# A change to a kernel

A Trainium2 kernel in raw Bass. Each change is traced through the code before it is run; then its result is given, and at the end why.

## The inputs

From the reference program:

~~~python
kernel_name = 'mk_xattn_seq_d2_seqx_r4_90d7a9'
~~~

The reference program's inputs, by name, type and shape:

~~~text
x: float32 [4, 512, 256]
ctx_768: float32 [4, 64, 192]
L0_xattn_ln1_w: float32 [256]
L0_xattn_ln1_b: float32 [256]
L0_xattn_ln2_w: float32 [192]
L0_xattn_ln2_b: float32 [192]
L0_xattn_ln3_w: float32 [256]
L0_xattn_ln3_b: float32 [256]
L0_xattn_Wq: float32 [256, 256]
L0_xattn_Wkv: float32 [192, 512]
L0_xattn_Wproj: float32 [256, 256]
L0_xattn_bproj: float32 [256]
L0_xattn_W1: float32 [256, 1024]
L0_xattn_b1: float32 [1024]
L0_xattn_W2: float32 [1024, 256]
L0_xattn_b2: float32 [256]
L1_xattn_ln1_g: float32 [256]
L1_xattn_ln1_b: float32 [256]
L1_xattn_ln2_g: float32 [256]
L1_xattn_ln2_b: float32 [256]
L1_xattn_ln3_g: float32 [256]
L1_xattn_ln3_b: float32 [256]
L1_xattn_q1_w: float32 [256, 256]
L1_xattn_k1_w: float32 [256, 256]
L1_xattn_v1_w: float32 [256, 256]
L1_xattn_o1_w: float32 [256, 256]
L1_xattn_o1_b: float32 [256]
L1_xattn_q2_w: float32 [256, 256]
L1_xattn_k2_w: float32 [256, 192]
L1_xattn_v2_w: float32 [256, 192]
L1_xattn_o2_w: float32 [256, 256]
L1_xattn_o2_b: float32 [256]
L1_xattn_ff1_w: float32 [2048, 256]
L1_xattn_ff1_b: float32 [2048]
L1_xattn_ff2_w: float32 [256, 1024]
L1_xattn_ff2_b: float32 [256]
~~~

## The kernel

This version passes the check below. Parts that the changes do not touch are left out, as marked.

~~~python
from contextlib import ExitStack
import concourse.bass as bass
from concourse import mybir
F32 = mybir.dt.float32
F32R = mybir.dt.float32r
ACT = mybir.ActivationFunctionType
ALU = mybir.AluOpType
AX = mybir.AxisListType
B, R, D, C, NK = 4, 512, 256, 192, 64
H, HD = 16, 16
T, F = R // 128, D // 128
CK = C // 2
HID = 4 * D
M = HID // 128
EPS = 1e-5
SCALE = float(HD) ** -0.5
LEVELS = 255.0
MAGIC = 1.5 * 2.0 ** 23
VW = 32
VS = HD + 1
VN = H * VS + VW - VS
W0 = {"kv": (2, 2 * D), "q": (2, D), "proj": (2, D), "w1": (2, HID), "w2": (M, D)}
W1 = {"q1": (2, D), "k1": (2, D), "v1": (2, D), "o1": (2, D), "k2": (2, D), "v2": (2, D), "q2": (2, D),
      "o2": (2, D), "ff1": (2, 2 * HID), "ff2": (M, D)}
QN = list(W1)
def offsets(widths):
    at, out = 0, {}
    for name, (tiles, n) in widths.items():
        out[name] = at
        at += tiles * n
    return out, at
# ... lines 32 to 34 left out
VEC = {"a1_g": 2, "a1_b": 2, "a2_g": 2, "a2_b": 2, "a3_g": 2, "a3_b": 2, "b1_g": 2, "b1_b": 2, "b2_g": 2,
       "b2_b": 2, "b3_g": 2, "b3_b": 2, "mlp0_b": M, "ff1_b": 2 * M}
OFFV, NV = {}, 0
# ... lines 38 to 40 left out
ROWS = ["bproj", "b2", "o1_b", "o2_b", "ff2_b"]
BIAS_AFTER = {"a1": "bproj", "a3": "b2", "b1": "o1_b", "b2": "o2_b", "b3": "ff2_b"}
LN_OF = {"xa": "a1", "sa": "b1", "xb": "b2"}
PROJ = {"xa": "proj", "sa": "o1", "xb": "o2"}
COST = {"load": (0, 0, 0, 4), "ctxz": (0, 1.2, 0, 3), "ctx": (0.3, 0.5, 1.4, 2.5), "ctxk": (2.0, 0.4, 0.6, 2.5),
        "ctxr": (0, 0, 0, 2), "ln": (0, 2.9, 0, 5.0), "lt": (0.9, 1.2, 2.4, 3.5), "q": (1.7, 1.3, 1.1, 2.8),
        "k": (1.7, 1.2, 1.0, 2.8), "v": (1.7, 0, 1.1, 1.8), "qr": (0, 0, 0, 5), "kr": (0, 0, 0, 5),
        "max:sa": (0.86, 2.45, 0, 0), "max:x": (1.7, 1.2, 0, 0), "neg": (0.45, 0.6, 0.5, 2.0),
        "negr": (0, 0, 0, 5.5), "exp:sa": (0.86, 0, 1.95, 0), "exp:x": (0.43, 0, 0.95, 0),
        "val:sa": (0.94, 0, 0, 0), "val:x": (0.94, 0, 0, 0), "out1": (1.8, 2.1, 0, 3.2), "out2": (0.9, 1.2, 1.0, 2.6),
        "out3": (1.7, 1.3, 0, 2.6), "mlp0": (1.3, 0.6, 1.0, 0), "down0": (1.3, 0, 0, 0), "mlp1": (1.7, 1.2, 1.0, 0),
        "down1": (0.9, 0, 0, 0), "store0": (0, 0, 0, 4), "store1": (0, 0, 0, 4), "stats": (0, 1.2, 0, 3),
        "statsff": (0, 8, 0, 9), "scalars": (0, 2, 0, 8), "round": (0, 0, 0, 6), "raw": (0, 0, 0, 6), "ones": (0, 0, 0, 2)}
SLACK = 2.0
def cost(st):
    name, *rest = st.split(":")
    if name in ("max", "exp", "val"):
        name += ":sa" if rest[0] == "sa" else ":x"
    return COST[name]
def attention_steps(inst):
    if inst == "sa":
        units = [f"{qd}:{kt}" for qd in range(4) for kt in range(T)]
        out = [f"max:sa:{h}" for h in range(8)] + ["neg:sa:0", "max:sa:8", "negr:sa:0"]
        out += [f"max:sa:{h}" for h in range(9, 12)]
        maxima = [f"max:sa:{h}" for h in range(12, H)]
        lead = 4
    else:
        units = [f"{qd}:0" for qd in range(4)]
        out = [f"max:{inst}:{t}" for t in range(T)] + [f"neg:{inst}:0", f"negr:{inst}:0"]
        maxima, lead = [], 0
    for i, u in enumerate(units):
        out.append(f"exp:{inst}:{u}")
        if i:
            out.append(f"val:{inst}:{units[i - 1]}")
        if i < lead:
            out.append(maxima[i])
        if lead and i == lead - 1:
            out.append("neg:sa:1")
        if lead and i == lead:
            out.append("negr:sa:1")
    return out + [f"val:{inst}:{units[-1]}"]
def thread(par):
    out = []
    turns = [(0, par), (0, par + 2), (1, par), (1, par + 2)]
    for n, (layer, b) in enumerate(turns):
        att = ["xa"] if layer == 0 else ["sa", "xb"]
        steps = [f"load:{layer}"]
        if n == 0:
            steps += ["ctxz", "ctx:xa", "ctxk:xa", "ctxr:xa"]
        for inst in att:
            a = LN_OF[inst]
            steps += [f"ln:{a}", f"lt:{a}"]
            if inst == "sa":
                steps += ["q:sa", "k:sa", "qr:sa", "v:sa", "kr:sa"]
            else:
                steps += [f"q:{inst}", f"qr:{inst}"]
            steps += attention_steps(inst) + [f"out1:{inst}", f"out2:{inst}", f"out3:{inst}"]
        a = "a3" if layer == 0 else "b3"
        steps += [f"ln:{a}", f"lt:{a}"]
        ahead = {}
        if n < 3:
            nl, nb = turns[n + 1]
            x_ = "xa" if nl == 0 else "xb"
            ahead = {0: ("ctxz", nb), 2: (f"ctx:{x_}", nb), 3: (f"ctxk:{x_}", nb), 5: (f"ctxr:{x_}", nb)}
            if nl:
                del ahead[0]
        steps = [(st, b) for st in steps]
        for m in range(M):
            steps.append((f"mlp{layer}:{m}", b))
            if m:
                steps.append((f"down{layer}:{m - 1}", b))
            if m in ahead:
                steps.append(ahead[m])
        steps += [(f"down{layer}:{M - 1}", b), (f"store{layer}", b)]
        out += steps
        if (layer, b) == (0, 3):
            out.insert(out.index(("out3:xa", 3)) + 1, ("ones", 0))
            out.append(("ones", 2))
        if (layer, b) == (0, 1):
            out.insert(out.index(("exp:xa:0:0", 1)), ("ones", 1))
    return out
QSMALL = 8
def order():
    quant = [("raw", 0)] + [("stats", i) for i in range(QSMALL)] + [("scalars", 0)]
    quant += [("round", i) for i in range(QSMALL)]
    quant += [("raw", 1), ("stats", 8), ("stats", 9), ("scalars", 1), ("round", 8), ("round", 9)]
    threads = [thread(0), thread(1), quant]
    needs = {("kr:sa", 0): ("ones", 0), ("raw", 1): (f"down0:{M - 1}", 3), ("q:sa", 0): ("round", QSMALL - 1),
             ("ctxk:xb", 0): ("round", QSMALL - 1), ("mlp1:0", 0): ("round", 9), ("ctxz", 2): ("ctxz", 1),
             ("raw", 0): ("ctxk:xa", 1)}
    def lock(st):
        take, give = [], []
        if st in ("exp:xa:0:0", "exp:sa:0:0", "exp:xb:0:0", "mlp0:0", "mlp1:0"):
            take.append("act")
        if st in ("out1:xa", "out1:sa", "out1:xb", f"down0:{M - 1}", f"down1:{M - 1}"):
            give.append("act")
        return take, give
    at, ready, held, done_, out = [0, 0, 0], [0.0, 6.0, 20.0], {}, set(), []
    pe = dve = act = 0.0
    while any(at[i] < len(threads[i]) for i in range(3)):
        best = None
        for i in range(3):
            if at[i] == len(threads[i]):
                continue
            st = threads[i][at[i]]
            if needs.get(st, st) not in done_ and st in needs:
                continue
            if any(held.get(x_, i) != i for x_ in lock(st[0])[0]):
                continue
            c = cost(st[0])
            start = max(ready[i], pe) if c[0] else ready[i]
            if best is None or start < best[0]:
                best = (start, i, st, c)
        start, i, st, c = best
        at[i] += 1
        out.append(st)
        done_.add(st)
        take, give = lock(st[0])
        for x_ in take:
            held[x_] = i
        for x_ in give:
            del held[x_]
        if c[0]:
            pe = start + c[0]
        if c[1]:
            dve = max(dve, start) + c[1]
        if c[2]:
            act = max(act, start) + c[2]
        ready[i] = start + max(c[0], c[3])
        slack = 0 if c[3] else SLACK
        if c[1]:
            ready[i] = max(ready[i], dve - slack)
        if c[2]:
            ready[i] = max(ready[i], act - slack)
    return out
ORDER = order()
def heads(h):
    return h // 8 * 4 + h % 8 // 2, h % 2
def bank_uses():
    plan, count, turn = {}, [0] * 8, {"long": 0, "short": 0}
    def use(key, kind="short"):
        first, n = (0, 2) if kind == "long" else (2, 6)
        k = first + turn[kind] % n
        turn[kind] += 1
        plan[key] = (k, count[k])
        count[k] += 1
    for st, b in ORDER:
# ... lines 188 to 221 left out
def prob_units():
    units, at = {}, 0
    for st, b in ORDER:
        if st.startswith("exp"):
            _, inst, qd, kt = st.split(":")
            n = 4 if inst == "sa" else 2
            units[(st, b)] = (at, n, inst != "sa" or int(kt) == T - 1)
            at += n
    return units
def program(nc, x, ctx_in, w0_in, w1_in, vec_in, rows_in, out):
    plan = bank_uses()
    units = prob_units()
    NP = 8
# ... lines 235 to 242 left out
    def sb(name, shape, dt, at=None):
        size = 4
        for n in shape[1:]:
            size *= n
        size = (size + 31) // 32 * 32
        if at is None:
            at = top[0]
            top[0] += size
        return nc.alloc_sbuf_tensor_at(name, shape, dt, offset=at), at + size
    def new(name, shape, dt=F32):
        return sb(name, shape, dt)[0]
# ... lines 254 to 265 left out
    qk_parts = new("qk_parts", [128, 2, 2, R], F32R)
    lo_at = top[0]
    ctx_lo = new("ctx_lo", [CK, 2, 128], F32R)
    ctx_full, _ = sb("ctx_full", [CK, 2, 128], F32, lo_at)
    q_stack = [new(f"q_stack{i}", [128, H // 2, R], F32R) for i in range(2)]
# ... lines 271 to 278 left out
    kc_parts = new("kc_parts", [128, 2, 2 * NK], F32R)
# ... lines 280 to 284 left out
    negmax = [new(f"negmax{i}", [128, T, H]) for i in range(2)]
    rsum = new("rsum", [128, H])
    NQ = len(QN)
    ext = new("ext", [128, 2 * NQ])
    allext = new("allext", [128, 2 * NQ])
    qs = new("qs", [128, 8, NQ])
    qhi = new("qhi", [128, NQ], F32R)
    prods = new("prods", [128, 4])
# ... lines 293 to 297 left out
    hid_lo, _ = sb("hid_lo", [128, 2, R], F32R, at)
# ... lines 299 to 303 left out
    wn_a, _ = sb("wn_a", [128, SPLIT1], F32R, raw_at)
    vx = [new("vx0", [128, T, VN])]
    k_stack, _ = sb("k_stack0", [128, H // 2, R], F32R, top[0])
    k_stack = [k_stack, k_stack1]
    whl = {"att": [new(f"w_att_{p_}", [128, SPLIT0], F32R) for p_ in ("hi", "lo")]}
    raw1b, _ = sb("raw1b", [128, N1 - SPLIT1], F32, top[0])
# ... lines 310 to 312 left out
    raw0, _ = sb("raw0", [128, N0], F32, arena)
    scr = {}
    for inst in ("xa", "sa", "xb"):
        for b in range(B):
            scr["q", inst, b] = nc.dram_tensor(f"q_{inst}{b}", (D, 3, R), F32, kind="Internal").ap()
            scr["k", inst, b] = nc.dram_tensor(f"k_{inst}{b}", (D, 3, R if inst == "sa" else NK), F32,
                                               kind="Internal").ap()
            scr["n", inst, b] = nc.dram_tensor(f"n_{inst}{b}", (H, 2, R), F32, kind="Internal").ap()
    mid = nc.dram_tensor("mid", (B, R, D), F32, kind="Internal").ap()
    assert top[0] <= 229376, top[0]
    with ExitStack() as stack:
        psum = stack.enter_context(nc.psum_tensor("banks", [128, 8, 512], F32))
        sems = {}
        def S(name):
            if name not in sems:
                sems[name] = stack.enter_context(nc.semaphore(name.replace(":", "_")))
            return sems[name]
        full = [S(f"bank_full{k}") for k in range(8)]
        free = [S(f"bank_free{k}") for k in range(8)]
        def bank(key):
            return psum[:, plan[key][0], :]
        def claim(pe, key):
            k, before = plan[key]
            if before:
                pe.wait_ge(free[k], before)
            return psum[:, k, :]
        def filled(eng, key):
            k, before = plan[key]
            eng.wait_ge(full[k], before + 1)
            return psum[:, k, :]
        def drained(eng, key):
            k, before = plan[key]
            eng.wait_ge(free[k], before + 1)
        def done(key):
            return full[plan[key][0]]
        def release(key):
            return free[plan[key][0]]
        def nth(b, per, j=0):
            return b * per + j + 1
        def weights(name, kt, a, n, rows_=128):
            if name in W0:
                o = OFF0[name] + kt * W0[name][1] + a
                pair, o = (whl["att"], o) if o < SPLIT0 else (whl["mlp"], o - SPLIT0)
                return tuple(p_[0:rows_, o:o + n] for p_ in pair)
            o = OFF1[name] + kt * W1[name][1] + a
            t_, o = (wn_a, o) if o < SPLIT1 else (wn_b, o - SPLIT1)
            return (t_[0:rows_, o:o + n],)
        def split_to(name, part):
            o, m_ = OFF0[name], W0[name][0] * W0[name][1]
            pair, o = (whl["att"], o) if o < SPLIT0 else (whl["mlp"], o - SPLIT0)
            return pair[part][:, o:o + m_]
        def raw1_of(i):
            o, m_ = OFF1[QN[i]], W1[QN[i]][0] * W1[QN[i]][1]
            if o < SPLIT1:
                return raw1a[:, o:o + m_], wn_a[:, o:o + m_]
            return raw1b[:, o - SPLIT1:o - SPLIT1 + m_], wn_b[:, o - SPLIT1:o - SPLIT1 + m_]
        def passes(xp, wp):
            return [(xp[0], wp[0]), (xp[1], wp[0])] + ([(xp[0], wp[1])] if len(wp) == 2 else [])
        def delta(name, parts=128):
            i = QN.index(name)
            return qs[0:parts, 0, i:i + 1]
        def col(name, i, parts=128):
            o = OFFV[name] + i
            return vec[0:parts, o:o + 1]
        def stack_of(inst, b):
            return k_stack[b % 2] if inst == "sa" else kc_stack[b % 2]
        def index_of(*names):
            found = [s_ for s_ in ORDER if s_[0] in names or s_[0].split(":")[0] in names]
            return found, {s_: i for i, s_ in enumerate(found)}
        qk_list, qk_index = index_of("q", "k")
        ctx_list, ctx_index = index_of("ctx")
        z_list, z_index = index_of("ctxz")
        mlp_list, mlp_index = index_of("mlp0", "mlp1")
        neg_list, neg_index = index_of("neg")
        out_list, out_index = index_of("out1")
        ln_index = {}
        for inst in ("a1", "a3", "b1", "b2", "b3"):
            for i, s_ in enumerate(index_of(f"ln:{inst}")[0]):
                ln_index[inst, s_[1]] = i
        q_seen, q_prev, neg_total = {}, {}, {}
        for par_ in range(2):
            qs_ = [s_ for s_ in qk_list if s_[0][:2] == "q:" and s_[1] % 2 == par_]
            for i, (st, b) in enumerate(qs_):
                inst = st.split(":")[1]
                q_seen[inst, b] = i + 1
                q_prev[inst, b] = (qs_[i - 1][0].split(":")[1], qs_[i - 1][1]) if i else None
            for i, (st, b) in enumerate(s_ for s_ in neg_list if s_[1] % 2 == par_):
                neg_total[st.split(":")[1], b] = 16 * 2 * (i + 1)
        q_scaled = {"q:sa": 0, "q:xb": 1}
        def last_use(eng, inst, b):
            filled(eng, ("pv", inst, b, 3))
        def kc_user(b, inst):
            turns = [("xa", b % 2), ("xa", b % 2 + 2), ("xb", b % 2), ("xb", b % 2 + 2)]
            i = turns.index((inst, b))
            return turns[i - 1] if i else None
        def kc_count(inst, b):
            return (0 if inst == "xa" else 2) + b // 2 + 1
        block = stack.enter_context(nc.Block())
        @block.sync
        def _(sp):
            def loaded(dst, src, sem):
                sp.dma_start(dst, src).then_inc(S(sem), 16)
            loaded(raw0[:, 0:OFF0["q"]], w0_in[:, 0:OFF0["q"]], "raw0_kv_loaded")
            for b in range(B):
# ... lines 417 to 425 left out
                        loaded(raw0[:, o:o + m_], w0_in[:, o:o + m_], f"raw0_{w}_loaded")
            for i in range(len(ROWS)):
                loaded(rows[:, i, :], rows_in[i:i + 1, :].broadcast_to([128, D]), "rows_loaded")
            def send(d, parts_of, kind, sem):
                hi_, lo_ = parts_of(0), parts_of(1)
                for slot, part in enumerate((hi_, lo_, hi_) if kind == "q" else (hi_, hi_, lo_)):
                    sp.dma_start(d[:, slot], part).then_inc(S(sem), 16)
            for st, b in ORDER:
                name, *rest = st.split(":")
                if name == "load":
                    layer = int(rest[0])
                    if (layer, b) in ((0, 0), (0, 1)):
                        continue
                    sp.wait_ge(S(f"stored{b % 2}"), 16 * (layer * 2 + b // 2))
                    loaded(xs[b % 2][:], (x if layer == 0 else mid)[b].rearrange("(t p) d -> p t d", p=128),
                           f"x_loaded{b % 2}")
# ... lines 442 to 451 left out
                elif name == "ctxk":
                    inst = rest[0]
                    drained(sp, (st, b, "K"))
                    send(scr["k", inst, b].rearrange("(m p) s n -> p s m n", p=128),
                         lambda part: kc_parts[:, part, :].bitcast(F32).rearrange("p (m n) -> p m n", m=2), "k",
                         "kc_sent")
                elif name == "ctxr":
                    inst = rest[0]
                    sp.wait_ge(S("kc_sent"), 48 * (ctx_index[(f"ctx:{inst}", b)] + 1))
                    before = kc_user(b, inst)
                    if before:
                        last_use(sp, *before)
                    else:
                        sp.wait_ge(S("kc_set"), 4)
                    src = scr["k", inst, b].rearrange("(hp par d) s n -> par (d s) hp n", par=2, d=HD)
                    for par in range(2):
                        r = 64 * par
                        sp.dma_start(kc_stack[b % 2][r:r + 3 * HD, :, par * NK:par * NK + NK].bitcast(F32),
                                     src[par]).then_inc(S(f"kc_stacked{b % 2}"), 16)
                elif name in ("q", "k"):
                    for m in range(F):
                        drained(sp, (st, b, m))
                    send(scr[name, rest[0], b].rearrange("(m p) s n -> p s m n", p=128),
                         lambda part: qk_parts[:, :, part, :].bitcast(F32), name, "qk_sent")
                elif name in ("qr", "kr"):
                    inst = rest[0]
                    sp.wait_ge(S("qk_sent"), 48 * (qk_index[(st[0] + st[2:], b)] + 1))
                    src = scr[name[0], inst, b].rearrange("(hp par d) s n -> par (d s) hp n", par=2, d=HD)
                    if name == "qr":
                        if q_prev[inst, b]:
                            last_use(sp, *q_prev[inst, b])
                        else:
                            sp.wait_ge(S("pool_set"), 4)
                        dst, sem = q_stack[b % 2], f"q_stacked{b % 2}"
                    else:
                        if b >= 2:
                            last_use(sp, "sa", b - 2)
                        else:
                            sp.wait_ge(S(f"k_ones_set{b}"), 2)
                        dst, sem = k_stack[b % 2], f"k_stacked{b % 2}"
                    for par in range(2):
                        r = 64 * par
                        sp.dma_start(dst[r:r + 3 * HD, :, :].bitcast(F32), src[par]).then_inc(S(sem), 16)
                elif name == "neg":
                    inst, g = rest[0], int(rest[1])
                    n = 8 if inst == "sa" else 16
# ... lines 498 to 500 left out
                elif name == "negr":
                    inst, g = rest[0], int(rest[1])
                    n = 8 if inst == "sa" else 16
                    sp.wait_ge(S("neg_sent"), 16 * (neg_index[(f"neg:{inst}:{g}", b)] + 1))
                    src = scr["n", inst, b][g * 8:g * 8 + n].rearrange("(par hp) q n -> par q hp n", par=2)
                    for par in range(2):
                        r = 64 * par + 3 * HD
                        sp.dma_start(q_stack[b % 2][r:r + 2, g * 4:g * 4 + n // 2, :].bitcast(F32),
                                     src[par]).then_inc(S(f"neg_stacked{b % 2}"), 16)
                elif name in ("store0", "store1"):
                    for t2 in range(T // 2):
                        drained(sp, (f"mlp{name[-1]}", "acc", b, t2))
                    sp.dma_start((mid if name == "store0" else out)[b].rearrange("(t p) d -> p t d", p=128),
                                 xs[b % 2][:]).then_inc(S(f"stored{b % 2}"), 16)
            for i in range(2):
                sp.wait_ge(S(f"stored{i}"), 16 * 4)
        @block.gpsimd
        def _(pool):
            nc.gpsimd.memset(ident[:], 0.0).then_inc(S("ident_zero"), 1)
            nc.gpsimd.memset(half[:], -0.5).then_inc(S("ident_zero"), 1)
            pool.wait_ge(S("ident_zero"), 2)
            nc.gpsimd.affine_select(out=ident[:], in_=ident[:], compare_op=ALU.not_equal, fill=1.0, base=0,
                                    pattern=[[-1, 128]], channel_multiplier=1).then_inc(S("ident_ready"), 1)
# ... lines 524 to 526 left out
            for i in range(2):
                nc.gpsimd.memset(q_stack[i][:].bitcast(F32), 0.0).then_inc(S("pool_set"), 1)
            def power(b, ready, n, var, out_, t):
                pool.wait_ge(ready, n)
                nc.gpsimd.tensor_scalar(vareps[:, 0:t], var, EPS, 1.0, ALU.add, ALU.mult).then_inc(S("vareps"), 1)
                power.n += 1
                pool.wait_ge(S("vareps"), power.n)
                return nc.gpsimd.tensor_tensor(out_, vareps[:, 0:t], half[:, 0:t], ALU.pow)
            power.n = 0
            step_n = chunks = 0
            latest = {}
            for st, b in ORDER:
# ... lines 539 to 544 left out
                elif name == "ln":
# ... lines 546 to 549 left out
                    if i == 0 and inst == "a1":
                        pool.wait_ge(S("rows_loaded"), 16 * len(ROWS))
                    pool.wait_ge(S(f"{inst}_rowz"), T * (i + 1))
                    r = ROWS.index(BIAS_AFTER[inst])
                    for t in range(T):
                        nc.gpsimd.tensor_tensor(xs[b % 2][:, t, :], xs[b % 2][:, t, :], rows[:, r, :],
                                                ALU.add).then_inc(S(f"{inst}_biased"), 1)
                    latest[f"{inst}_biased"] = T * (i + 1)
                elif name == "scalars":
                    pool.wait_ge(S("extremes"), 2 * (QSMALL if b == 0 else NQ))
                    if b:
                        pool.wait_ge(S("quant_scalars"), 1)
                    nc.gpsimd.partition_all_reduce(allext[:], ext[:], 128,
                                                   bass.bass_isa.ReduceOp.max).then_inc(S("extremes_all"), 1)
                    latest["extremes_all"] = b + 1
                elif name == "round":
                    raw, ints = raw1_of(b)
                    pool.wait_ge(S("quant_scalars"), 1 if b < QSMALL else 2)
                    for a in range(0, raw.shape[1], 2 * R):
                        n = min(2 * R, raw.shape[1] - a)
                        v = raw[:, a:a + n]
                        nc.gpsimd.tensor_scalar(v, v, qs[:, 1, b:b + 1], MAGIC, ALU.mult, ALU.add).then_inc(
                            S("round_step"), 1)
                        pool.wait_ge(S("round_step"), step_n + 1)
                        nc.gpsimd.tensor_scalar(v, v, qs[:, 3, b:b + 1], qs[:, 4, b:b + 1], ALU.max,
                                                ALU.min).then_inc(S("round_step"), 1)
                        step_n += 2
                        chunks += 1
                        pool.wait_ge(S("round_step"), step_n)
                        nc.gpsimd.tensor_scalar(ints[:, a:a + n], v, -MAGIC, None, ALU.add).then_inc(
                            S("integers"), 1)
                    latest["integers"] = chunks
                elif name == "ones":
                    if b == 0:
                        filled(pool, ("out3:xa", B - 1, 1))
                    elif b == 1:
                        pool.wait_ge(S("w0_split"), len(W0))
                    else:
                        filled(pool, ("mlp0", "acc", B - 1, 1))
                        nc.gpsimd.memset(vx[1][:], 1.0).then_inc(S("v_ones_set1"), 1)
                        continue
                    for own, count in latest.items():
                        pool.wait_ge(S(own), count)
                    for par in range(2):
                        nc.gpsimd.memset(k_stack[b][64 * par + 32:64 * par + 64, :, :].bitcast(F32), 1.0).then_inc(
                            S(f"k_ones_set{b}"), 1)
                        pool.wait_ge(S(f"k_ones_set{b}"), 1 + par)
        @block.tensor
        def _(pe):
            def product(out_, pairs, lhs_is_w):
                for i, (xp, wp) in enumerate(pairs):
                    lhs, rhs = (wp, xp) if lhs_is_w else (xp, wp)
                    last = nc.tensor.matmul(out_, lhs, rhs, start=(i == 0), stop=(i == len(pairs) - 1))
                return last
            def parts(b, kt, a, n):
                return (hiT[b % 2][:, kt, a:a + n], loT[b % 2][:, kt, a:a + n])
            def wait_weights(name):
                if name in W0:
                    pe.wait_ge(S("w0_split"), list(W0).index(name) + 1)
                else:
                    pe.wait_ge(S("integers"), sum(-(-W1[w][0] * W1[w][1] // (2 * R))
                                                  for w in QN[:QN.index(name) + 1]))
            pe.wait_ge(S("ident_ready"), 1)
            for st, b in ORDER:
# ... lines 614 to 673 left out
                        mm.then_inc(done((st, b, t2)), 1)
                elif name == "max":
                    inst, i = rest[0], int(rest[1])
                    pe.wait_ge(S(f"q_stacked{b % 2}"), 32 * q_seen[inst, b])
                    ks = stack_of(inst, b)
                    if inst == "sa":
                        pe.wait_ge(S(f"k_stacked{b % 2}"), 32 * (b // 2 + 1))
                        hp, par = heads(i)
                        r = 64 * par
                        for t in range(T):
# ... lines 684 to 707 left out
                elif name == "exp":
                    inst, qd, kt = rest[0], int(rest[1]), int(rest[2])
                    ks = stack_of(inst, b)
                    behind = 32 if inst == "sa" and qd < 2 else 0
                    pe.wait_ge(S(f"neg_stacked{b % 2}"), neg_total[inst, b] - behind)
                    for j in range(4 if inst == "sa" else 2):
                        o = claim(pe, (st, b, j))
                        if inst == "sa":
# ... lines 716 to 812 left out
        def _(act):
            def split0(i):
                w = list(W0)[i]
                o, m_ = OFF0[w], W0[w][0] * W0[w][1]
                act.wait_ge(S(f"raw0_{w}_loaded"), 16)
                nc.scalar.copy(split_to(w, 0), raw0[:, o:o + m_]).then_inc(S("w0_hi"), 1)
            split0(0)
            act.wait_ge(S("vectors_loaded"), 16)
            for st, b in ORDER:
# ... lines 822 to 838 left out
                elif name == "ctxk":
                    inst = rest[0]
                    n = ctx_index[(f"ctx:{inst}", b)]
                    o = filled(act, (st, b, "K"))
                    if n:
                        act.wait_ge(S("kc_sent"), 48 * n)
                    nc.scalar.copy(kc_parts[:, 0, :], o[:, 0:2 * NK]).then_inc(S("kc_hi"), 1)
                    o = filled(act, (st, b, "V"))
                    before = kc_user(b, inst)
# ... lines 848 to 853 left out
                    if inst == "xa":
                        nc.scalar.copy(v_, src).then_inc(release((st, b, "V")), 1)
                    else:
                        nc.scalar.mul(v_, src, delta("v2")).then_inc(release((st, b, "V")), 1)
                    if (inst, b) in (("xa", 0), ("xa", 1)):
                        for i in ((1, 2), (3, 4))[b]:
# ... lines 860 to 868 left out
                elif name in ("q", "k"):
                    i = qk_index[(st, b)]
                    for m in range(F):
                        o = filled(act, (st, b, m))
                        if i and m == 0:
                            act.wait_ge(S("qk_sent"), 48 * i)
                        if st in q_scaled:
                            nc.scalar.mul(qk_parts[:, m, 0, :], o, prods[:, q_scaled[st]:q_scaled[st] + 1]).then_inc(
                                S("qk_hi"), 1)
                        else:
                            nc.scalar.copy(qk_parts[:, m, 0, :], o).then_inc(S("qk_hi"), 1)
                elif name == "v":
                    if b >= 2:
# ... lines 882 to 897 left out
                elif name == "exp":
                    first, n, _last = units[(st, b)]
                    if first == 0:
                        act.wait_ge(S("w0_split"), len(W0))
                    for j in range(n):
                        tile = first + j
# ... lines 904 to 940 left out
        def _(dve):
            def split0(i):
                w = list(W0)[i]
                o, m_ = OFF0[w], W0[w][0] * W0[w][1]
                dve.wait_ge(S("w0_hi"), i + 1)
                nc.vector.tensor_tensor(split_to(w, 1), raw0[:, o:o + m_], split_to(w, 0),
                                        ALU.subtract).then_inc(S("w0_split"), 1)
# ... lines 948 to 956 left out
            for st, b in ORDER:
# ... lines 958 to 1061 left out
                elif name == "out3":
                    inst = rest[0]
                    ln = LN_OF[inst]
                    dve.wait_ge(S(f"{ln}_biased"), T * (ln_index[ln, b] + 1))
                    for t2 in range(T // 2):
                        o = filled(dve, (st, b, t2)).rearrange("p (t d) -> p t d", t=2)
# ... lines 1068 to 1074 left out
                elif name in ("mlp0", "mlp1"):
# ... lines 1076 to 1078 left out
                    if name == "mlp1":
                        o = filled(dve, (st, b, "h"))
                        drained(dve, (st, b, "g"))
                        nc.vector.scalar_tensor_tensor(out=hid[:, s_, :], in0=o, scalar=ffb[:, m:m + 1],
                                                       in1=gate[:, s_, :], op0=ALU.add, op1=ALU.mult).then_inc(
                            release((st, b, "h")), 1)
                    dve.wait_ge(S("hid_hi"), u + 1)
                    nc.vector.tensor_tensor(hid_lo[:, s_, :], hid[:, s_, :], hid_hi[:, s_, :],
                                            ALU.subtract).then_inc(S("hid_lo"), 1)
                elif name in ("down0", "down1") and int(rest[0]) == M - 1:
                    mlp, ln = (("mlp0", "a3"), ("mlp1", "b3"))[int(name[-1])]
                    dve.wait_ge(S(f"{ln}_biased"), T * (ln_index[ln, b] + 1))
                    for t2 in range(T // 2):
                        o = filled(dve, (mlp, "acc", b, t2)).rearrange("p (t d) -> p t d", t=2)
# ... lines 1093 to 1097 left out
                                                                 op0=ALU.mult, op1=ALU.add)
                        ins.then_inc(release((mlp, "acc", b, t2)), 1)
                elif name == "stats":
                    w = QN[b]
                    raw, _ints = raw1_of(b)
                    p_ = CK if w in ("k2", "v2") else 128
                    dve.wait_ge(S(f"raw1_{w}_loaded"), 16)
                    nc.vector.tensor_reduce(ext[0:p_, b:b + 1], raw[0:p_, :], AX.X, ALU.max).then_inc(
                        S("extremes"), 1)
                    nc.vector.tensor_reduce(ext[0:p_, NQ + b:NQ + b + 1], raw[0:p_, :], AX.X, ALU.min,
                                            negate=True).then_inc(S("extremes"), 1)
                elif name == "scalars":
                    dve.wait_ge(S("extremes_all"), b + 1)
                    lo_, hi_ = ((0, QSMALL), (QSMALL, NQ))[b]
                    def step(ins):
                        ins.then_inc(S("scalar_step"), 1)
                        steps[0] += 1
                        dve.wait_ge(S("scalar_step"), steps[0])
                    mx, nmn = allext[:, lo_:hi_], allext[:, NQ + lo_:NQ + hi_]
                    dl, inv, span, low, high, t0, t1, zp = (qs[:, i, lo_:hi_] for i in range(8))
                    qh = qhi[:, lo_:hi_]
                    step(nc.vector.tensor_tensor(span, mx, nmn, ALU.add))
# ... lines 1120 to 1145 left out
_VECTORS = {"a1_g": "L0_xattn_ln1_w", "a1_b": "L0_xattn_ln1_b", "a2_g": "L0_xattn_ln2_w", "a2_b": "L0_xattn_ln2_b",
# ... lines 1147 to 1149 left out
def kernel(**inputs):
# ... lines 1151 to 1155 left out
    def pack(weights, widths):
        cols = []
        for name, w in weights.items():
            tiles, n = widths[name]
            rows_ = w.shape[0] // tiles
            tile = _np.zeros((128, tiles, n), w.dtype)
            tile[:rows_] = w.reshape(tiles, rows_, n).transpose(1, 0, 2)
            cols.append(tile.reshape(128, tiles * n))
        return _np.ascontiguousarray(_np.concatenate(cols, axis=1))
# ... lines 1165 to 1176 left out
    args = [nc.dram_tensor(k, v.shape, _mybir.dt.from_np(v.dtype), kind="ExternalInput").ap()
            for k, v in arrays.items()]
    o = nc.dram_tensor("out_0_dram", (B, R, D), _mybir.dt.float32, kind="ExternalOutput").ap()
# ... lines 1180 to 1183 left out
~~~

## The check

Each version is built for the chip and then run in the instruction-level simulator with its race detector on. The run must end, and the outputs must be finite and agree with the reference within bounds. A version can fail by a data race, a semaphore race, a deadlock, NaN or inf, wrong values, a read of memory that it has not written, or a refusal by the build. The simulator fills memory that was never written with NaN and refuses most reads of bytes that still belong to an earlier tile.

## Change 1, to the kernel above

~~~diff
--- before.py
+++ after.py
@@ -42,41 +42,39 @@
 BIAS_AFTER = {"a1": "bproj", "a3": "b2", "b1": "o1_b", "b2": "o2_b", "b3": "ff2_b"}
 LN_OF = {"xa": "a1", "sa": "b1", "xb": "b2"}
 PROJ = {"xa": "proj", "sa": "o1", "xb": "o2"}
-COST = {"load": (0, 0, 0, 4), "ctxz": (0, 1.2, 0, 3), "ctx": (0.3, 0.5, 1.4, 2.5), "ctxk": (2.0, 0.4, 0.6, 2.5),
-        "ctxr": (0, 0, 0, 2), "ln": (0, 2.9, 0, 5.0), "lt": (0.9, 1.2, 2.4, 3.5), "q": (1.7, 1.3, 1.1, 2.8),
-        "k": (1.7, 1.2, 1.0, 2.8), "v": (1.7, 0, 1.1, 1.8), "qr": (0, 0, 0, 5), "kr": (0, 0, 0, 5),
-        "max:sa": (0.86, 2.45, 0, 0), "max:x": (1.7, 1.2, 0, 0), "neg": (0.45, 0.6, 0.5, 2.0),
-        "negr": (0, 0, 0, 5.5), "exp:sa": (0.86, 0, 1.95, 0), "exp:x": (0.43, 0, 0.95, 0),
+COST = {"load": (0, 0, 0, 4), "ctxz": (0, 1.2, 0, 3), "ctx": (0.3, 0.5, 1.4, 2.5), "ctxk": (2.0, 0.4, 0.6, 6.5),
+        "ctxr": (0, 0, 0, 0.5), "ln": (0, 2.9, 0, 5.5), "lt": (0.9, 1.2, 2.4, 3.5), "q": (1.7, 1.3, 1.1, 7),
+        "k": (1.7, 1.2, 1.0, 1.7), "v": (1.7, 0, 1.1, 3), "qr": (0, 0, 0, 4.5), "kr": (0, 0, 0, 4.5),
+        "q:sa": (1.7, 1.3, 1.1, 1.7), "qr:sa:0": (0, 0, 0, 2.2), "kr:sa:0": (0, 0, 0, 0.2),
+        "qr:sa:1": (0, 0, 0, 0.2), "qr:xa:0": (0, 0, 0, 1.2), "qr:xb:0": (0, 0, 0, 1.2),
+        "max:sa": (0.86, 2.45, 0, 0), "max:x": (1.7, 1.2, 0, 0), "neg": (0.45, 0.6, 0.5, 4.3),
+        "neg:sa:0": (0.45, 0.6, 0.5, 0.5), "neg:sa:1": (0.45, 0.6, 0.5, 0.5), "negr:sa:0": (0, 0, 0, 0.1),
+        "negr:sa:1": (0, 0, 0, 0.1), "negr": (0, 0, 0, 3), "exp:sa": (0.86, 0, 1.95, 0), "exp:x": (0.43, 0, 0.95, 0),
         "val:sa": (0.94, 0, 0, 0), "val:x": (0.94, 0, 0, 0), "out1": (1.8, 2.1, 0, 3.2), "out2": (0.9, 1.2, 1.0, 2.6),
         "out3": (1.7, 1.3, 0, 2.6), "mlp0": (1.3, 0.6, 1.0, 0), "down0": (1.3, 0, 0, 0), "mlp1": (1.7, 1.2, 1.0, 0),
-        "down1": (0.9, 0, 0, 0), "store0": (0, 0, 0, 4), "store1": (0, 0, 0, 4), "stats": (0, 1.2, 0, 3),
-        "statsff": (0, 8, 0, 9), "scalars": (0, 2, 0, 8), "round": (0, 0, 0, 6), "raw": (0, 0, 0, 6), "ones": (0, 0, 0, 2)}
+        "down1": (0.9, 0, 0, 0), "store0": (0, 0, 0, 4), "store1": (0, 0, 0, 4), "stats": (0, 2.2, 0, 3),
+        "scalars": (0, 2, 0, 8), "round": (0, 0, 0, 6), "raw": (0, 0, 0, 9), "ones": (0, 0, 0, 2)}
 SLACK = 2.0
 def cost(st):
     name, *rest = st.split(":")
+    if st in COST:
+        return COST[st]
     if name in ("max", "exp", "val"):
         name += ":sa" if rest[0] == "sa" else ":x"
     return COST[name]
 def attention_steps(inst):
     if inst == "sa":
+        out = [f"max:sa:{h}" for h in range(8)] + ["neg:sa:0", "max:sa:8", "max:sa:9", "negr:sa:0"]
+        out += [f"max:sa:{h}" for h in range(10, H)] + ["neg:sa:1"]
         units = [f"{qd}:{kt}" for qd in range(4) for kt in range(T)]
-        out = [f"max:sa:{h}" for h in range(8)] + ["neg:sa:0", "max:sa:8", "negr:sa:0"]
-        out += [f"max:sa:{h}" for h in range(9, 12)]
-        maxima = [f"max:sa:{h}" for h in range(12, H)]
-        lead = 4
     else:
+        out = [f"max:{inst}:{t}" for t in range(T)] + [f"neg:{inst}:0", f"negr:{inst}:0"]
         units = [f"{qd}:0" for qd in range(4)]
-        out = [f"max:{inst}:{t}" for t in range(T)] + [f"neg:{inst}:0", f"negr:{inst}:0"]
-        maxima, lead = [], 0
     for i, u in enumerate(units):
         out.append(f"exp:{inst}:{u}")
         if i:
             out.append(f"val:{inst}:{units[i - 1]}")
-        if i < lead:
-            out.append(maxima[i])
-        if lead and i == lead - 1:
-            out.append("neg:sa:1")
-        if lead and i == lead:
+        if inst == "sa" and i == 2:
             out.append("negr:sa:1")
     return out + [f"val:{inst}:{units[-1]}"]
 def thread(par):
@@ -91,9 +89,9 @@
             a = LN_OF[inst]
             steps += [f"ln:{a}", f"lt:{a}"]
             if inst == "sa":
-                steps += ["q:sa", "k:sa", "qr:sa", "v:sa", "kr:sa"]
+                steps += ["q:sa", "k:sa", "v:sa", "qr:sa:0", "kr:sa:0", "qr:sa:1", "kr:sa:1"]
             else:
-                steps += [f"q:{inst}", f"qr:{inst}"]
+                steps += [f"q:{inst}", f"qr:{inst}:0", f"qr:{inst}:1"]
             steps += attention_steps(inst) + [f"out1:{inst}", f"out2:{inst}", f"out3:{inst}"]
         a = "a3" if layer == 0 else "b3"
         steps += [f"ln:{a}", f"lt:{a}"]
@@ -120,10 +118,13 @@
             out.insert(out.index(("exp:xa:0:0", 1)), ("ones", 1))
     return out
 QSMALL = 8
+CHUNKS = [(i, a, min(4 * D, W1[w][0] * W1[w][1] - a)) for i, w in enumerate(QN)
+          for a in range(0, W1[w][0] * W1[w][1], 4 * D)]
+NCH = len(CHUNKS)
 def order():
     quant = [("raw", 0)] + [("stats", i) for i in range(QSMALL)] + [("scalars", 0)]
     quant += [("round", i) for i in range(QSMALL)]
-    quant += [("raw", 1), ("stats", 8), ("stats", 9), ("scalars", 1), ("round", 8), ("round", 9)]
+    quant += [("raw", 1)] + [("stats", i) for i in range(QSMALL, NCH)] + [("scalars", 1), ("round", 8), ("round", 9)]
     threads = [thread(0), thread(1), quant]
     needs = {("kr:sa", 0): ("ones", 0), ("raw", 1): (f"down0:{M - 1}", 3), ("q:sa", 0): ("round", QSMALL - 1),
              ("ctxk:xb", 0): ("round", QSMALL - 1), ("mlp1:0", 0): ("round", 9), ("ctxz", 2): ("ctxz", 1),
@@ -285,8 +286,9 @@
     negmax = [new(f"negmax{i}", [128, T, H]) for i in range(2)]
     rsum = new("rsum", [128, H])
     NQ = len(QN)
-    ext = new("ext", [128, 2 * NQ])
-    allext = new("allext", [128, 2 * NQ])
+    ext = new("ext", [128, 2 * NCH])
+    allext = new("allext", [128, 2 * NCH])
+    ffext = new("ffext", [128, 2, NQ - QSMALL])
     qs = new("qs", [128, 8, NQ])
     qhi = new("qhi", [128, NQ], F32R)
     prods = new("prods", [128, 4])
@@ -426,10 +428,10 @@
                         loaded(raw0[:, o:o + m_], w0_in[:, o:o + m_], f"raw0_{w}_loaded")
             for i in range(len(ROWS)):
                 loaded(rows[:, i, :], rows_in[i:i + 1, :].broadcast_to([128, D]), "rows_loaded")
-            def send(d, parts_of, kind, sem):
-                hi_, lo_ = parts_of(0), parts_of(1)
-                for slot, part in enumerate((hi_, lo_, hi_) if kind == "q" else (hi_, hi_, lo_)):
-                    sp.dma_start(d[:, slot], part).then_inc(S(sem), 16)
+            def send(d, parts_, kind, sem):
+                both, one = (0, 2) if kind == "q" else (1, 0)
+                sp.dma_start(d[:, both:both + 2], parts_(0, 2)).then_inc(S(sem), 16)
+                sp.dma_start(d[:, one:one + 1], parts_(0, 1)).then_inc(S(sem), 16)
             for st, b in ORDER:
                 name, *rest = st.split(":")
                 if name == "load":
@@ -452,12 +454,12 @@
                 elif name == "ctxk":
                     inst = rest[0]
                     drained(sp, (st, b, "K"))
-                    send(scr["k", inst, b].rearrange("(m p) s n -> p s m n", p=128),
-                         lambda part: kc_parts[:, part, :].bitcast(F32).rearrange("p (m n) -> p m n", m=2), "k",
-                         "kc_sent")
+                    for m in range(F):
+                        send(scr["k", inst, b][m * 128:m * 128 + 128],
+                             lambda a, n: kc_parts[:, a:a + n, m * NK:m * NK + NK].bitcast(F32), "k", "kc_sent")
                 elif name == "ctxr":
                     inst = rest[0]
-                    sp.wait_ge(S("kc_sent"), 48 * (ctx_index[(f"ctx:{inst}", b)] + 1))
+                    sp.wait_ge(S("kc_sent"), 64 * (ctx_index[(f"ctx:{inst}", b)] + 1))
                     before = kc_user(b, inst)
                     if before:
                         last_use(sp, *before)
@@ -471,27 +473,29 @@
                 elif name in ("q", "k"):
                     for m in range(F):
                         drained(sp, (st, b, m))
-                    send(scr[name, rest[0], b].rearrange("(m p) s n -> p s m n", p=128),
-                         lambda part: qk_parts[:, :, part, :].bitcast(F32), name, "qk_sent")
+                        send(scr[name, rest[0], b][m * 128:m * 128 + 128],
+                             lambda a, n: qk_parts[:, m, a:a + n, :].bitcast(F32), name, f"qk_sent{m}")
                 elif name in ("qr", "kr"):
-                    inst = rest[0]
-                    sp.wait_ge(S("qk_sent"), 48 * (qk_index[(st[0] + st[2:], b)] + 1))
-                    src = scr[name[0], inst, b].rearrange("(hp par d) s n -> par (d s) hp n", par=2, d=HD)
+                    inst, m = rest[0], int(rest[1])
+                    sp.wait_ge(S(f"qk_sent{m}"), 32 * (qk_index[(f"{name[0]}:{inst}", b)] + 1))
+                    src = scr[name[0], inst, b][m * 128:m * 128 + 128].rearrange(
+                        "(hp par d) s n -> par (d s) hp n", par=2, d=HD)
                     if name == "qr":
                         if q_prev[inst, b]:
                             last_use(sp, *q_prev[inst, b])
                         else:
                             sp.wait_ge(S("pool_set"), 4)
-                        dst, sem = q_stack[b % 2], f"q_stacked{b % 2}"
+                        dst, sem = q_stack[b % 2], f"q_stacked{b % 2}_{m}"
                     else:
                         if b >= 2:
                             last_use(sp, "sa", b - 2)
                         else:
                             sp.wait_ge(S(f"k_ones_set{b}"), 2)
-                        dst, sem = k_stack[b % 2], f"k_stacked{b % 2}"
+                        dst, sem = k_stack[b % 2], f"k_stacked{b % 2}_{m}"
                     for par in range(2):
                         r = 64 * par
-                        sp.dma_start(dst[r:r + 3 * HD, :, :].bitcast(F32), src[par]).then_inc(S(sem), 16)
+                        sp.dma_start(dst[r:r + 3 * HD, 4 * m:4 * m + 4, :].bitcast(F32), src[par]).then_inc(
+                            S(sem), 16)
                 elif name == "neg":
                     inst, g = rest[0], int(rest[1])
                     n = 8 if inst == "sa" else 16
@@ -556,7 +560,7 @@
                                                 ALU.add).then_inc(S(f"{inst}_biased"), 1)
                     latest[f"{inst}_biased"] = T * (i + 1)
                 elif name == "scalars":
-                    pool.wait_ge(S("extremes"), 2 * (QSMALL if b == 0 else NQ))
+                    pool.wait_ge(S("extremes"), 2 * (QSMALL if b == 0 else NCH))
                     if b:
                         pool.wait_ge(S("quant_scalars"), 1)
                     nc.gpsimd.partition_all_reduce(allext[:], ext[:], 128,
@@ -674,10 +678,11 @@
                         mm.then_inc(done((st, b, t2)), 1)
                 elif name == "max":
                     inst, i = rest[0], int(rest[1])
-                    pe.wait_ge(S(f"q_stacked{b % 2}"), 32 * q_seen[inst, b])
+                    for m in (i // 8,) if inst == "sa" else range(F):
+                        pe.wait_ge(S(f"q_stacked{b % 2}_{m}"), 32 * q_seen[inst, b])
                     ks = stack_of(inst, b)
                     if inst == "sa":
-                        pe.wait_ge(S(f"k_stacked{b % 2}"), 32 * (b // 2 + 1))
+                        pe.wait_ge(S(f"k_stacked{b % 2}_{i // 8}"), 32 * (b // 2 + 1))
                         hp, par = heads(i)
                         r = 64 * par
                         for t in range(T):
@@ -841,7 +846,7 @@
                     n = ctx_index[(f"ctx:{inst}", b)]
                     o = filled(act, (st, b, "K"))
                     if n:
-                        act.wait_ge(S("kc_sent"), 48 * n)
+                        act.wait_ge(S("kc_sent"), 64 * n)
                     nc.scalar.copy(kc_parts[:, 0, :], o[:, 0:2 * NK]).then_inc(S("kc_hi"), 1)
                     o = filled(act, (st, b, "V"))
                     before = kc_user(b, inst)
@@ -870,8 +875,8 @@
                     i = qk_index[(st, b)]
                     for m in range(F):
                         o = filled(act, (st, b, m))
-                        if i and m == 0:
-                            act.wait_ge(S("qk_sent"), 48 * i)
+                        if i:
+                            act.wait_ge(S(f"qk_sent{m}"), 32 * i)
                         if st in q_scaled:
                             nc.scalar.mul(qk_parts[:, m, 0, :], o, prods[:, q_scaled[st]:q_scaled[st] + 1]).then_inc(
                                 S("qk_hi"), 1)
@@ -1098,13 +1103,12 @@
                                                                  op0=ALU.mult, op1=ALU.add)
                         ins.then_inc(release((mlp, "acc", b, t2)), 1)
                 elif name == "stats":
-                    w = QN[b]
-                    raw, _ints = raw1_of(b)
-                    p_ = CK if w in ("k2", "v2") else 128
-                    dve.wait_ge(S(f"raw1_{w}_loaded"), 16)
-                    nc.vector.tensor_reduce(ext[0:p_, b:b + 1], raw[0:p_, :], AX.X, ALU.max).then_inc(
-                        S("extremes"), 1)
-                    nc.vector.tensor_reduce(ext[0:p_, NQ + b:NQ + b + 1], raw[0:p_, :], AX.X, ALU.min,
+                    i, a, n = CHUNKS[b]
+                    p_ = CK if QN[i] in ("k2", "v2") else 128
+                    raw = raw1_of(i)[0][0:p_, a:a + n]
+                    dve.wait_ge(S(f"raw1_{QN[i]}_loaded"), 16)
+                    nc.vector.tensor_reduce(ext[0:p_, b:b + 1], raw, AX.X, ALU.max).then_inc(S("extremes"), 1)
+                    nc.vector.tensor_reduce(ext[0:p_, NCH + b:NCH + b + 1], raw, AX.X, ALU.min,
                                             negate=True).then_inc(S("extremes"), 1)
                 elif name == "scalars":
                     dve.wait_ge(S("extremes_all"), b + 1)
@@ -1113,7 +1117,15 @@
                         ins.then_inc(S("scalar_step"), 1)
                         steps[0] += 1
                         dve.wait_ge(S("scalar_step"), steps[0])
-                    mx, nmn = allext[:, lo_:hi_], allext[:, NQ + lo_:NQ + hi_]
+                    mx, nmn = allext[:, 0:QSMALL], allext[:, NCH:NCH + QSMALL]
+                    if b:
+                        at_ = QSMALL
+                        for i in range(QSMALL, NQ):
+                            n = sum(c_[0] == i for c_ in CHUNKS)
+                            src = allext[:].rearrange("p (k c) -> p k c", k=2)[:, :, at_:at_ + n]
+                            step(nc.vector.tensor_reduce(ffext[:, :, i - QSMALL], src, AX.X, ALU.max))
+                            at_ += n
+                        mx, nmn = ffext[:, 0, :], ffext[:, 1, :]
                     dl, inv, span, low, high, t0, t1, zp = (qs[:, i, lo_:hi_] for i in range(8))
                     qh = qhi[:, lo_:hi_]
                     step(nc.vector.tensor_tensor(span, mx, nmn, ALU.add))
~~~

### Trace

1. The hunks, in order.
- `COST`, `cost`: new estimates and exact-name keys; they alter `ORDER` only.
- `attention_steps`: all sixteen `max:sa` precede the first `exp`; `negr:sa:1` comes at unit 2.
- `thread`: `qr` and `kr` become `qr:inst:m`, `kr:sa:m`; `v:sa` moves ahead of them.
- `CHUNKS`, `NCH`, `quant`: stats per chunk of 1024 columns. The `needs` dict beneath is unchanged.
- `ext`, `allext` widen to `2 * NCH`; `ffext` is new.
- `send`: two DMAs instead of three, with new slot numbers.
- `ctxk`, `ctxr`: `kc_sent` counts 64 per step.
- `q`/`k`, `qr`/`kr`: `qk_sent{m}`, `q_stacked{b%2}_{m}`, `k_stacked{b%2}_{m}`.
- Pool `scalars`: waits for `2 * NCH`.
- PE `max`, ACT `q`/`k`: waits on the new semaphores; ACT `ctxk`: a new count on `kc_sent`.
- DVE `stats`, `scalars`: chunked reductions into `ext`, folded into `ffext`.

2. Slots in `send`. `scr["q"]` and `scr["k"]` are `(D, 3, n)`, so dim 1 has size 3 with slots 0, 1, 2. The old layout is q = (hi, lo, hi) and k = (hi, hi, lo). For kind q, `both, one = (0, 2)`: `d[:, 0:2]` takes hi and lo, and `d[:, 2:3]` takes hi, which matches. For kind k, `(1, 0)`: `d[:, 1:3]` takes hi and lo, and `d[:, 0:1]` takes hi, which matches. In the `q` and `k` steps, shapes are [128, 2, 512] and [128, 1, 512] on both sides. In `ctxk`, `kc_parts[:, a:a+n, m*64:m*64+64]` is the old `(m n)` split. The lambdas are called inside the loop, so `m` is current.

3. `kc_sent`. Each `ctxk` adds 2 × 2 × 16 = 64, and `ctxr` waits `64 * (index + 1)`. Can a later step's increments fill the count? The next sends follow `drained(sp, (st, b, "K"))`, which follows the ACT copy behind `act.wait_ge(S("kc_sent"), 64 * n)`. No send of step n+1 is issued before the count holds all of step n, so every waited value is a full total.

4. `qk_sent{m}`. Each q or k step adds 32 per m. In `sa`, with `q:sa` at index i and `k:sa` at i+1, `qr:sa:0` waits `32 * (i + 1)` on `qk_sent0`. The k sends for m follow ACT's `wait_ge(S(f"qk_sent{m}"), 32 * i)` at index i+1, which is `32 * (i + 1)`. So that value is reached by q's DMAs alone. The same wait, now made for each m, guards the overwrite of `qk_parts[:, m]`. The key `f"{name[0]}:{inst}"` gives `q:sa`, `k:sa`, `q:xa`, all in `qk_index`.

5. Stacks. Rows `m*128..m*128+127` hold 4 head pairs × 2 × 16, and go to `dst[..., 4*m:4*m+4, :]`. `heads(i)` gives hp = 0..3 for i < 8 and 4..7 for i ≥ 8, so `i // 8` names the right half. `q_stacked{..}_{m}` gains 32 per q step and is waited at `32 * q_seen`. `k_stacked` is waited at 32 for b = 0, 1 and 64 for b = 2, 3. `exp` at `qd < 2` waits `neg_total - 32`, met by `negr:sa:0`; `qd = 2` starts at unit 8, after `negr:sa:1` at unit 2. These counts close.

6. Chunks. Eight weights of 512 columns give chunks 0..7. `ff1` is 2 × 2048 = 4096 columns, chunks 8..11. `ff2` is 8 × 256 = 2048 columns, chunks 12..13. `NCH` = 14, and `extremes` ends at 28, as Pool waits. `at_` runs 8 (n = 4), then 12 (n = 2). `src` is [128, 2, n] and the output `ffext[:, :, j]` is [128, 2]; each reduce goes through `step`, so `span` reads it after a wait. Both halves take max, right for a negated minimum. The first `partition_all_reduce(allext[:], ext[:])` reads all 28 columns, of which 8..13 and 22..27 have no stats yet. Any fill of `ext` lies in lines left out (524 to 526, 948 to 956) and is not guessed at. SBUF grows by 32 + 32 + 32 bytes; the total cannot be formed.

7. The rename against `needs`. The entry reads `("kr:sa", 0): ("ones", 0)`. After the change the steps are `("kr:sa:0", 0)` and `("kr:sa:1", 0)`, so `st in needs` is false and the entry is dead. In the kernel, `kr` for b < 2 still does `sp.wait_ge(S(f"k_ones_set{b}"), 2)`. That count comes from Pool's `ones` with b = 0, which first does `filled(pool, ("out3:xa", B - 1, 1))`. Thread 1 inserts it right after `("out3:xa", 3)`. Does SP block on it before issuing DMAs that `out3:xa` of batch 3 needs? That depends on whether `kr:sa:0` of batch 0 can precede `qr:xa` or `negr:xa:0` of batch 3 in `ORDER`.

8. What else holds thread 0 back. `("q:sa", 0)` needs `("round", 7)`, which follows `("raw", 0)`, needing only `("ctxk:xa", 1)`. Thread 2 from ready 20 takes about 9 + 8×3 + 8 + 8×6 ≈ 90 units, early. The `act` lock is the real tie. It is held from `exp:xa:0:0` to `out1:xa`, and from `mlp0:0` to `down0:7`. Thread 0 must finish `mlp0` and `down0` of batch 2, then `store0`, `load:1`, `ln:b1`, `lt:b1`, `q:sa`, `k:sa`, `v:sa`, `qr:sa:0`: 4 + 4 + 5.5 + 3.5 + 1.7 + 1.7 + 3 + 2.2 ≈ 25.6 units after `down0:7` of batch 2.

9. Where thread 1 stands then. It starts 6 units behind and has the same steps apart from `ones`. In turn 0 thread 0 takes the lock at `mlp0:0` after `out2`, `out3`, `ln`, `lt` (about 14 units after its `out1`). Thread 1's short exp section falls in that gap, and its MLP waits for thread 0's MLP, about 8 × 2.6 ≈ 21 PE units. So thread 1 lags by about one MLP. Thread 0's turn 1 needs load, ln, lt, q, qr (4+4+5.5+3.5+7+1.2+4.5 ≈ 30), four maxima (7), neg and negr (7), about 44 units to its exp, past thread 1's MLP. With the `ctxz`, `ctx`, `ctxk` and `ctxr` steps inside the MLP counted too, thread 1 reaches exp of batch 3 more than 30 units after thread 0's exp of batch 2. Thread 0 reaches `mlp0:0` of batch 2 about 8 + 3 + 14 ≈ 25 units after its exp. By these estimates thread 0 takes the lock first; the other order is looked at too. Either way `qr:xa` and `negr:xa:0` of batch 3 come before that exp, so before `down0:7` of batch 2 or near it, and well before `kr:sa:0`.

10. The two orders. If batch 3 takes the lock first, `out3:xa` of batch 3 precedes the MLP's end. If thread 0 takes it first, batch 3's exp starts after `down0:7` of batch 2, and exp, val, `out1`, `out2`, `out3` take about 8 + 3.2 + 2.6 + 2.6 ≈ 16 units, under 25.6. Even with `kr:sa:0` ahead of `ones`, SP would only stall. Pool and PE reach `out3:xa` and `ones` without later SP work, since `exp` to `out3` show no SP branch in the printed lines. PE's `max:sa:0` ahead of `out3:xa` of batch 3 would close a cycle, but it comes about 30 units after `down0:7`, against 16. The suspicion closes by margin, not by a line.

11. Moved `v:sa` for batch 0. Its destination and waits lie in lines 882 to 897, left out. `vx[1]` is set by `("ones", 2)` at the end of thread 1's batch 3, ahead of batch 1's `v:sa` in the same thread. `bank_uses` and `prob_units` follow `ORDER`; the body of `bank_uses` is left out.

12. Forecast. Slots, shapes and every changed count agree. No fault is certain on the printed lines. The riskiest point is the dead `needs` entry, a possible deadlock on `k_ones_set0`; the estimated schedule puts `ones` 0 ahead, and `sp.wait_ge(S(f"k_ones_set{b}"), 2)` keeps the DMA into `k_stack[0]` ordered after the memset. Second is the unseen fill of the wider `ext`. The version is expected to pass.

Verdict before the run: it passes the check (chance of passing: 66 in 100).

### Result

The version failed with a semaphore race.

~~~text
SemaphoreRace: SP (I-396) increments semaphore 150:neg_stacked1 from 96 to 112 and is not ordered after PE (I-3627)'s wait for it >= 96, which can be met by SP (I-386) (incremented it to 80), SP (I-387) (incremented it to 96) and also by SP (I-387) (incremented it to 96) and this update: on hardware the wait may pass after either.
~~~

## Trying a fix

The message names `neg_stacked1`. SP's I-386 and I-387 raise it to 80 and 96, PE's I-3627 waits for 96, and SP's I-396 raises 96 to 112. Parity 1 counts 32 for `xa` of batch 1, 64 for `xa` of batch 3, then 96 and 128 for `negr:sa:0` and `negr:sa:1` of batch 1. `exp` with `qd < 2` waits for `neg_total - 32`, which is 96. Previously `max:sa:12` to `max:sa:15` and `neg:sa:1` followed the first `exp` on PE, so the second group's DMAs came after that wait. The changed `attention_steps` puts `neg:sa:1` before every `exp`, which removes that order. Step 5 checked totals only. With the one semaphore and this partial wait kept, the repair must order group 1's increments after the wait or after group 0's. A wait in `negr` supplies the latter for both parities and keeps the new order.

~~~diff
--- before.py
+++ after.py
@@ -507,4 +507,6 @@
                     n = 8 if inst == "sa" else 16
                     sp.wait_ge(S("neg_sent"), 16 * (neg_index[(f"neg:{inst}:{g}", b)] + 1))
+                    if g:
+                        sp.wait_ge(S(f"neg_stacked{b % 2}"), neg_total[inst, b] - 32)
                     src = scr["n", inst, b][g * 8:g * 8 + n].rearrange("(par hp) q n -> par q hp n", par=2)
                     for par in range(2):
~~~

Before `negr:sa:1` issues its DMAs, SP waits for both DMAs of `negr:sa:0`, 96 for batch 1. The increments to 112 and 128 then come after all that PE's wait counts. Only DMAs already issued by SP are needed, so the wait cannot close a cycle, and no total or space changes. What remains is a second fault hidden by the first, in the left-out `neg` lines or the wider `ext`; passing is more likely. Chance of passing: 77 in 100.

The patched version passed the check.

The run confirms that the added wait orders `negr:sa:1` behind both DMAs of `negr:sa:0`, and that no second fault shows in the simulator; the patched version was not run on a chip. The patch cures the fault. It gives up having both groups' `negr` DMAs in flight together, and SP's later DMAs wait behind it too. Placing `"neg:sa:1"` after the first `exp` in `attention_steps` is another place to mend; it was not run.

## Why change 1 failed

The rule that decides the case comes from the message. The Trainium skill, DMA: Bandwidth & Descriptors, states the hazard behind it: early completions of a later DMA on a shared semaphore can fill a count that is meant for an earlier one.

Before the change, PE's own order protected the wait at the first `exp`, as far as the left-out `neg` lines tie SP's `neg` send to PE's `neg` step. Units 4 to 7 only repeat a wait already met.

On a chip the semaphore ordering is lost as well. Stale rows would need a group 0 DMA still in flight after six further maxima; this is not run.

The trace in hindsight. Step 5 went wrong: "`exp` at `qd < 2` waits `neg_total - 32`, met by `negr:sa:0`; `qd = 2` starts at unit 8, after `negr:sa:1` at unit 2. These counts close." It checked that the count is reached, not that only `negr:sa:0` can reach it. The place of `negr:sa:1` in `ORDER` does not by itself hold SP behind PE's `exp`, since the only semaphore that the failing `negr` branch waits on is `neg_sent`.

Step 1 recorded the moved maxima and missed that `"neg:sa:1"` moved ahead of every `exp`. The question asked of `kc_sent` in step 3, put to `neg_stacked` with `behind = 32`, would have shown the race. Step 12's "every changed count agree" overlooked this unchanged partial wait. Its forecast did not list the wait as a risk, although the wait, the increments and the new step order are printed; the `neg` lines between them are left out.

The dead `("kr:sa", 0)` entry of step 7 is untouched by the patch; the patched version met no deadlock in the simulator.

To carry over. When a change reorders steps, recheck every wait for less than the full total of a shared DMA semaphore, such as `neg_total - behind`. Find what keeps the next DMA on that semaphore from being issued until the wait has passed or the increments it counts have landed, since a place in the schedule list orders nothing across engines.
